# A change to a kernel

A Trainium2 kernel in raw Bass. Each change is traced through the code before it is run; then its result is given, and at the end why.

## The inputs

The reference program's inputs, by name, type and shape:

~~~text
r_item_emb_d128: float32 [2048, 128]
r_item_id: int32 [2048]
r_likes_level: int32 [2048]
r_views_level: int32 [2048]
r_item_seq: int32 [2048, 50]
L0_rec_item_table: float32 [91718, 128]
L0_rec_cate_table: float32 [11, 128]
L0_rec_mm_w: float32 [128, 128]
L0_rec_mm_b: float32 [128]
L0_rec_mm_ln_g: float32 [128]
L0_rec_mm_ln_b: float32 [128]
L0_rec_aw1: float32 [512, 64]
L0_rec_ab1: float32 [64]
L0_rec_aw2: float32 [64, 1]
L0_rec_ab2: float32 [1]
L0_rec_se_w1: float32 [5, 2]
L0_rec_se_b1: float32 [2]
L0_rec_se_w2: float32 [2, 5]
L0_rec_se_b2: float32 [5]
L0_rec_bil_W: float32 [4, 128, 128]
L0_rec_cross_K: float32 [2, 1920, 1920]
L0_rec_cross_bias: float32 [2, 1920]
L0_rec_w1: float32 [1920, 512]
L0_rec_b1: float32 [512]
L0_rec_ln1g: float32 [512]
L0_rec_ln1b: float32 [512]
L0_rec_w2: float32 [512, 256]
L0_rec_b2: float32 [256]
L0_rec_ln2g: float32 [256]
L0_rec_ln2b: float32 [256]
L0_rec_w3: float32 [256, 1]
L0_rec_b3: float32 [1]
~~~

## The kernel

This version passes the check below. Parts that the changes do not touch are left out, as marked.

~~~python
from contextlib import ExitStack
import concourse.bass as bass
from concourse import mybir
ALU = mybir.AluOpType
ACT = mybir.ActivationFunctionType
AX = mybir.AxisListType
F32 = mybir.dt.float32
F32R = mybir.dt.float32r
I32 = mybir.dt.int32
P = 128
EMB = 128
SEQ = 50
HID = 64
# ... lines 14 to 19 stand in the diff
NB = TPC * P
GRP = 10
SUB = 5
NG = SEQ // GRP
KG = 5
UNITS = FEATS // KG
H1 = 512
H2 = 256
# ... lines 28 to 33 stand in the diff
MASKED = -1.0e9
DMA = 16
ROWS = {}
_at = 0
for _name, _n in (("mm_b", EMB), ("mm_g", EMB), ("mm_lb", EMB), ("ab1", HID), ("aw2", HID), ("b1", H1),
                  ("b2", H2), ("se_w1", 2 * FIELDS), ("se_b1", 2), ("se_w2", 2 * FIELDS), ("se_b2", FIELDS),
# ... lines 40 to 50 left out
BLOCKS = 2 * FEATS * UNITS
STREAM = BLOCKS + FEATS
STEPS = 2 * FEATS
# ... lines 54 to 60 left out
        self.layer, self.n = (None, None) if chunk is None else divmod(k, FEATS)
# ... lines 62 to 65 left out
def make_plan():
# ... lines 67 to 74 left out
    for c in range(1, CHUNKS):
        at = open_steps + STEPS * (c - 1)
        where += [[at + k for k in ks] for ks in GROUP_STEPS[TILES[c]]]
    for t, ks in enumerate(where):
        for g, k in enumerate(ks):
            plan[k].grp = plan[k + 1].open = plan[k + 2].summed = (t, g)
        s, last = ks[0], ks[-1]
        plan[s - 3].aim = plan[s - 2].swing = plan[s - 1].share = plan[s].neg = t
        plan[max(s - 5, 0)].fetch = t
        plan[last + 2].fold = plan[last + 3].gate = plan[last + 4].lift = plan[last + 5].pair = t
# ... lines 85 to 103 stand in the diff
def build(nc, idx_d, table_d, cate_d, embT_d, rows_d, cols_d, mmw_d, aw1_d, bil_d, kx_d, w1_d, w2_d, out_d, ntiles):
    assert sum(TILES) == ntiles
# ... lines 106 to 111 stand in the diff
            return ctx.enter_context(nc.semaphore(name))
        dnn_d = nc.dram_tensor("dnn_scratch", (FEATS, P, ntiles, P), F32, kind="Internal").ap()
        img_d = nc.dram_tensor("img_scratch", (ntiles, P, EMB), F32, kind="Internal").ap()
        xps = ps("xps", [P, BANKS + 1, 512])
        FCB = BANKS
        mps = xps[:, FCB, :]
        aps = ps("aps", [P, 2 * 512])
        tps = aps[:, 0:SUB * P]
        gps = aps[:, SUB * P:(SUB + 1) * P]
# ... lines 121 to 133 stand in the diff
        teT = sb("teT", [P, 2, SUB * P])
        hidT = teT[:, 0, :]
        idx_all = sb("idx_all", [P, ntiles, SEQ + 3], I32)
        S = sb("S", [P, SBUFS, FIELDS, EMB])
# ... lines 138 to 148 left out
        cb = tiny[:, 0:2]
# ... lines 150 to 164 left out
        dn = sb("dn", [P, TPC * H1 // P, P])
# ... lines 166 to 180 left out
        bil = sb("bil", [P, 4, EMB])
# ... lines 182 to 191 left out
        def col(name, k, n=1):
            a, _ = COLS[name]
            return cols[:, a + k:a + k + n]
# ... lines 195 to 210 left out
        raw_landed = [sem(f"raw_landed{i}") for i in range(RING)]
        raw_free = sem("raw_free")
        split_free = sem("split_free")
# ... lines 214 to 226 stand in the diff
        tp_ready = sem("tp_ready")
        tp_free = sem("tp_free")
# ... lines 229 to 236 left out
        sum_done = sem("sum_done")
        scaled = sem("scaled")
# ... lines 239 to 253 left out
        dn_full = sem("dn_full")
# ... lines 255 to 263 left out
        res_ready = sem("res_ready")
        out_stored = sem("out_stored")
# ... lines 266 to 277 stand in the diff
            return e[:, g * GRP + 2 * s + u, :]
        block = ctx.enter_context(nc.Block())
        @block.sync
        def _(sp):
            sp.dma_start(idx_all[:], idx_d).then_inc(idx_in, DMA)
            sp.dma_start(dn[:].rearrange("p f b -> p (f b)"), embT_d).then_inc(img_in, DMA)
            sp.dma_start(mmw, mmw_d).then_inc(img_in, DMA)
            sp.dma_start(img_rows.rearrange("p q n -> p (q n)"), rows_d[:, 0:IMG_ROWS]).then_inc(img_in, DMA)
            sp.dma_start(rows[:], rows_d[:, IMG_ROWS:NROWS]).then_inc(consts_in, DMA)
            sp.dma_start(cols[:], cols_d).then_inc(consts_in, DMA)
# ... lines 288 to 306 stand in the diff
        @block.gpsimd
        def _(pool):
# ... lines 309 to 312 left out
            pool.wait_ge(idx_in, DMA)
            def gather(dst, table, t, s, landed):
                nc.gpsimd.indirect_dma_start(
                    out=dst, out_offset=None, in_=table,
                    in_offset=bass.IndirectOffsetOnAxis(ap=idx_all[:, t, s:s + 1], axis=0),
                ).then_inc(landed, DMA)
# ... lines 319 to 334 left out
        def _(pe):
            mm = nc.tensor.matmul
            def images():
                pe.wait_ge(img_in, 3 * DMA)
                for t in range(ntiles):
                    last = mm(xps[:, t // 4, (t % 4) * P:(t % 4 + 1) * P], dn[:, t, :], mmw, start=True, stop=True)
                last.then_inc(img_mm, 1)
            def transposes(t, g, u, swing=False):
                if u == 0:
                    pe.wait_ge(e_landed[g], (t + 1) * (DMA * GRP))
                pe.wait_ge(tp_free, 1).then_inc(tp_free, -1)
                for s in range(SUB):
                    last = nc.tensor.transpose(tps[:, s * P:(s + 1) * P], e_sub(g, u, s), ident[:])
                if swing:
                    pe.wait_ge(tgt_ready, 1).then_inc(tgt_ready, -1)
                    last = nc.tensor.transpose(gps, tgt[:], ident[:])
                last.then_inc(tp_ready, 1)
# ... lines 352 to 355 left out
            def hidden():
                pe.wait_ge(te_ready, 2).then_inc(te_ready, -2)
                pe.wait_ge(hps_free, 1).then_inc(hps_free, -1)
                for a, b in ((0, 512), (512, SUB * P)):
                    for u in range(2):
                        last = mm(hsum[u * HID:(u + 1) * HID, a:b], A12[:], eT[:, u, a:b], start=True, stop=False)
                    if b == SUB * P:
                        last.then_inc(eT_free, 2)
                    for u in range(2):
                        last = mm(hsum[u * HID:(u + 1) * HID, a:b], A3[:], teT[:, u, a:b], start=False, stop=True)
                last.then_inc(h_ready, 1)
            def score():
                pe.wait_ge(hid_ready, 1).then_inc(hid_ready, -1)
                for s in range(SUB):
                    last = mm(hscore[:, 2 * s:2 * s + 2], hidT[:, s * P:(s + 1) * P], col("aw2h", 0, 2), start=True, stop=True)
                last.then_inc(score_ready, 1)
            def head_share(t):
# ... lines 373 to 375 left out
                mm(mps[:, P:2 * P], A02[:], tT[:, par, :], start=True, stop=True)
                mm(mps[:, 2 * P:2 * P + 1], tT[:, par, :], avec[:], start=True, stop=True).then_inc(m_ready, 1)
            def tail_turn(t):
                pe.wait_ge(se_ready, 1).then_inc(se_ready, -1)
                pe.wait_ge(tp_free, 1).then_inc(tp_free, -1)
# ... lines 381 to 393 stand in the diff
                if kg == 0:
                    pe.wait_ge(bank_free, 1).then_inc(bank_free, -1)
                pe.wait_ge(w_ready, 1).then_inc(w_ready, -1)
                for i in range(KG):
                    k = kg * KG + i
                    if n == 0:
                        pe.wait_ge(x_ready, 1).then_inc(x_ready, -1)
                    wh, wl = Wh[:, kg, i * P:(i + 1) * P], Wl[:, kg, i * P:(i + 1) * P]
                    m0 = mm(out, wh, Xh[:, k, 0:nb], start=(k == 0), stop=False)
# ... lines 403 to 415 stand in the diff
                    pe.wait_ge(x_ready, 1).then_inc(x_ready, -1)
                    s = k % RING
                    for b in tiles:
                        if k == 0 and b < BANKS:
                            pe.wait_ge(bank_free, 1).then_inc(bank_free, -1)
                        elif k == 0:
                            pe.wait_ge(bank4_free, 1).then_inc(bank4_free, -1)
                        out = xps[:, b, :]
                        xh, xl = X0h[:, k, b * P:(b + 1) * P], X0l[:, k, b * P:(b + 1) * P]
                        m0 = mm(out, xh, Wh[:, s, 0:H1], start=(k == 0), stop=False)
# ... lines 426 to 436 stand in the diff
            def fc_turn1(j, bank=FCB):
                pe.wait_ge(h1n_ready, 1).then_inc(h1n_ready, -1)
                if bank == FCB:
                    pe.wait_ge(bank4_free, 1).then_inc(bank4_free, -1)
                for k in range(H1 // P):
                    last = nc.tensor.transpose(xps[:, bank, k * P:(k + 1) * P], h1[:, j, k * P:(k + 1) * P], ident[:])
                last.then_inc(fT_ready, 1)
            def fc_w2(j, bank=FCB):
# ... lines 445 to 447 left out
                for k in range(H1 // P):
                    last = mm(xps[:, bank, 0:H2], h1_T(j)[:, k, :], w2[:, k, :], start=(k == 0), stop=(k == H1 // P - 1))
                last.then_inc(fmm_ready, 1)
            def fc_turn2(pair, bank=FCB):
# ... lines 452 to 454 left out
                for k in range(H2 // P):
                    for i in range(2):
                        at = (2 * k + i) * P
                        last = nc.tensor.transpose(xps[:, bank, at:at + P], h2(2 * pair + i)[:, k * P:(k + 1) * P], ident[:])
                last.then_inc(fT_ready, 1)
            def fc_w3(T):
                pe.wait_ge(g_ready, T // 2).then_inc(g_ready, -(T // 2))
                pe.wait_ge(bank4_free, 1).then_inc(bank4_free, -1)
                for j in range(T):
                    for k in range(H2 // P):
                        last = mm(mps[:, j:j + 1], g2T(j // 2, k)[:, j % 2, :], col("w3", k), start=(k == 0),
                                  stop=(k == H2 // P - 1))
                last.then_inc(fmm_ready, 1)
            def opening_step(p):
# ... lines 469 to 476 left out
                if p.grp:
                    transposes(*p.grp, 1, p.swing is not None)
                elif p.swing is not None:
                    head_turn()
# ... lines 481 to 487 stand in the diff
                if T and 2 <= k < T + 2:
                    fc_turn1(k - 2)
                if T and k == T + 3:
                    fc_turn2(0)
                if p.lift is not None:
                    tail_turn(p.lift)
# ... lines 494 to 500 left out
                if p.grp:
                    transposes(*p.grp, 1, p.swing is not None)
                elif p.swing is not None:
# ... lines 504 to 506 left out
                products(p.chunk, p.layer, p.n, 2)
                if T and 2 <= k < T + 2:
                    fc_w2(k - 2)
                if T > 2 and k == T + 3:
                    fc_turn2(1)
# ... lines 512 to 518 stand in the diff
            for p in opening:
                if p.lift == 0:
                    pe.wait_ge(late_in, 2 * DMA)
                opening_step(p)
            for c in range(CHUNKS):
# ... lines 524 to 526 left out
            T = TILES[-1]
# ... lines 528 to 537 left out
            nc.tensor.transpose(xps[0:ntiles, FCB, 0:P], probs[:, :], ident[:]).then_inc(probsT_ready, 1)
        @block.scalar
        def _(act):
            af = nc.scalar.activation
            def done(ins):
                link(act, act_done, ins)
            def images():
                act.wait_ge(img_var, 1).then_inc(img_var, -1)
                af(img_sd, img_mv[:, :, 1], ACT.Sqrt, bias=eps[:]).then_inc(img_sd_ready, 1)
                act.wait_ge(img_norm, 1).then_inc(img_norm, -1)
                flat = dn[:].rearrange("p t n -> p (t n)")
                af(flat, flat, ACT.Gelu).then_inc(img_gelu, 1)
                act.wait_ge(img_gelu, 1).then_inc(img_gelu, -1)
                act.dma_start(img_d.rearrange("t p n -> p t n"), dn[:]).then_inc(img_stored, DMA)
                act.wait_ge(img_stored, DMA)
            def head_fetch(t):
                b = t % SBUFS
                act.dma_start(S[:, b, 3, :], img_d[t]).then_inc(img_landed[b], DMA)
# ... lines 556 to 569 left out
            def exps(g):
# ... lines 571 to 573 left out
                done(af(pw[:], sc[:, g, :], ACT.Exp, bias=nmax[:, g:g + 1], accum_out=gsum[:, g:g + 1]))
                act.sem_inc(p_ready, 1)
            def weigh(g, part):
                for s in part:
                    x = e[:, g * GRP + s, :]
                    last = af(x, x, ACT.Copy, scale=pw[:, s:s + 1])
                if s == GRP - 1:
                    last.then_inc(weighed, 1)
            def tail_gate():
# ... lines 583 to 615 stand in the diff
            def fc_sd(T):
                act.wait_ge(fvar_ready, 1).then_inc(fvar_ready, -1)
                af(fsd[:, 0:T], fmv[:, 0:T, 1], ACT.Sqrt, bias=eps[:]).then_inc(fsd_ready, 1)
            def fc_gelu1(j, bank=FCB):
                act.wait_ge(fT_ready, 1).then_inc(fT_ready, -1)
                for k in range(H1 // P):
                    last = af(h1_T(j)[:, k, :], xps[:, bank, k * P:(k + 1) * P], ACT.Gelu, scale=col("g1", k), bias=col("lb1", k))
                done(last)
# ... lines 624 to 626 left out
            def fc_gelu2(pair, bank=FCB):
                act.wait_ge(fT_ready, 1).then_inc(fT_ready, -1)
                for k in range(H2 // P):
                    last = af(g2T(pair, k), xps[:, bank, 2 * k * P:2 * (k + 1) * P].rearrange("p (t b) -> p t b", t=2),
                              ACT.Gelu, scale=col("g2", k), bias=col("lb2", k))
                done(last)
                if bank == FCB:
# ... lines 634 to 641 stand in the diff
                if p.summed:
                    weigh(p.summed[1], range(WEIGH_SPLIT, GRP))
                if p.gate is not None:
                    tail_gate()
                if p.lift is not None:
                    tail_copy(p.lift)
                if p.grp:
                    copy_eT(0)
# ... lines 650 to 663 stand in the diff
                    head_fetch(p.fetch)
                if T > 2 and k == T + 4:
# ... lines 666 to 668 left out
                if p.layer and p.n == 0:
                    x_hi(c, 0, FEATS - 1)
                if p.gate is not None:
# ... lines 672 to 688 left out
                if p.n:
                    x_hi(c, p.layer, p.n - 1)
# ... lines 691 to 695 left out
            def w1_stage(c):
                for k in range(FEATS):
# ... lines 698 to 704 stand in the diff
            act.sem_inc(eT_free, 2)
            act.wait_ge(consts_ok, 1).then_inc(consts_ok, -1)
# ... lines 707 to 715 stand in the diff
                w1_stage(c)
            T = TILES[-1]
# ... lines 718 to 724 left out
            af(probs[:], logits[:], ACT.Exp, scale=-1.0).then_inc(lexp_ready, 1)
        @block.vector
        def _(dve):
            v = nc.vector
            def done(ins):
                link(dve, dve_done, ins)
            def images():
# ... lines 732 to 736 left out
                for t in range(ntiles):
                    last = v.bn_stats(img_stats[:, t, :], dn[:, t, :])
                done(last)
                for t in range(ntiles):
                    last = v.bn_aggr(img_mv[:, t, :], img_stats[:, t, :])
                last.then_inc(img_var, 1)
                dve.wait_ge(img_sd_ready, 1).then_inc(img_sd_ready, -1)
                done(v.reciprocal(img_sd, img_sd))
                for t in range(ntiles):
                    last = v.tensor_scalar(dn[:, t, :], dn[:, t, :], img_mv[:, t, 0:1], img_sd[:, t:t + 1],
# ... lines 747 to 749 left out
                v.tensor_tensor(dn[:], dn[:], wide(2), ALU.add).then_inc(img_norm, 1)
            def head_aim(t):
                par, b = t % 2, t % SBUFS
                dve.wait_ge(img_landed[b], (t // SBUFS + 1) * DMA)
                dve.wait_ge(feat_landed[b], (t // SBUFS + 1) * (3 * DMA))
# ... lines 755 to 764 left out
            def times_target(t, u):
                par = t % 2
                dve.wait_ge(eT_ready, 1).then_inc(eT_ready, -1)
                v.tensor_tensor(teT[:, u, :].rearrange("p (s b) -> p s b", s=SUB), eT[:, u, :].rearrange("p (s b) -> p s b", s=SUB),
                                tT[:, par:par + 1, :].to_broadcast([P, SUB, P]), ALU.mult).then_inc(te_ready, 1)
# ... lines 770 to 774 left out
            def softmax_max(t, g):
# ... lines 776 to 784 left out
                v.tensor_scalar(nmax[:, g:g + 1], gmax[:], -1.0, before, ALU.mult, ALU.min).then_inc(sc_ready, 1)
# ... lines 786 to 794 left out
            def history_sum(g, out, a, b, n):
                at = g * GRP
                x = e[:, at + a:at + a + n, :]
                v.tensor_tensor(x if out is None else out, x if out is None else e[:, at + a, :],
                                e[:, at + b:at + b + n, :] if out is None else e[:, at + b, :], ALU.add).then_inc(hist_done, 1)
# ... lines 800 to 819 left out
            def tail_fold(t):
# ... lines 821 to 831 left out
                done(v.tensor_tensor(se10[:].rearrange("p (f j) -> p f j", j=2),
                                     se2[:].rearrange("p (o j) -> p o j", o=1).to_broadcast([P, FIELDS, 2]), w2v, ALU.mult))
                done(v.tensor_reduce(g5[:], se10[:].rearrange("p (f j) -> p f j", j=2), AX.X, ALU.add))
                done(v.tensor_tensor(g5[:], g5[:], row("se_b2"), ALU.add))
                dve.sem_inc(gate_ready, 1)
            def tail_gate_apply(t):
                b = t % SBUFS
                dve.wait_ge(gexp_ready, 1).then_inc(gexp_ready, -1)
                done(v.tensor_scalar(g5[:], g5[:], 1.0, None, ALU.add))
                done(v.reciprocal(g5[:], g5[:]))
# ... lines 842 to 866 stand in the diff
            def w_out():
                dve.wait_ge(lo_done, 1).then_inc(lo_done, -1)
                dve.sem_inc(w_ready, 1)
                dve.sem_inc(raw_free, 1)
            def r_lo(c, k):
                rs = raw_slot["r", c, k]
                dve.wait_ge(hi_done, 1).then_inc(hi_done, -1)
                done(v.tensor_tensor(X0l[:, k, 0:span(c)], raw[:, rs, 0:span(c)], X0h[:, k, 0:span(c)].bitcast(F32), ALU.subtract))
# ... lines 875 to 907 stand in the diff
                done(v.bn_aggr(fmv[:, j, :], fstats[:]))
# ... lines 909 to 911 left out
            def fc_norm(j, x):
                return v.tensor_scalar(x, x, fmv[:, j, 0:1], frstd[:, j:j + 1], ALU.subtract, ALU.mult)
# ... lines 914 to 931 left out
            def h1_bias(b):
                done(v.tensor_tensor(h1[:, b, :], xps[:, b, :], row("b1"), ALU.add))
                dve.sem_inc(bank_free if b < BANKS else bank4_free, 1)
            def h1_rest(c):
                dve.wait_ge(mm_done, 1).then_inc(mm_done, -1)
                for b in range(1, TILES[c]):
                    h1_bias(b)
                if TILES[c] < BANKS:
                    dve.sem_inc(bank_free, BANKS - TILES[c])
            def opening_step(p):
                if p.neg is not None:
                    head_neg(p.neg)
                if p.summed:
                    history(*p.summed)
# ... lines 946 to 952 stand in the diff
                    times_target(p.grp[0], 0)
                    times_target(p.grp[0], 1)
                if p.gate is not None:
                    tail_gate_apply(p.gate)
                if p.fold is not None:
# ... lines 958 to 969 stand in the diff
                    x_sum(c, prev[2])
# ... lines 971 to 977 left out
                if p.neg is not None:
# ... lines 979 to 989 left out
                unit_out(c, 3 * k + 1)
# ... lines 991 to 997 stand in the diff
                    times_target(p.grp[0], 0)
# ... lines 999 to 1004 left out
                if p.gate is not None:
# ... lines 1006 to 1022 left out
            def w1_stage(c):
                for k in range(FEATS):
                    if k == 0:
                        x_sum(c, FEATS - 1)
                        x_scale(c, 1, FEATS - 1)
                        x_end(c, 1, FEATS - 1)
                    if k == FEATS - 1:
                        dve.wait_ge(mm_done, 1).then_inc(mm_done, -1)
                        h1_bias(0)
                    unit(c, BLOCKS + k)
# ... lines 1033 to 1039 stand in the diff
            dve.sem_inc(bank4_free, 1)
            dve.sem_inc(hps_free, 1)
            done(v.memset(eps[:], EPS))
            dve.wait_ge(consts_in, (NCONST - 1) * DMA)
            done(v.tensor_tensor(A02[:, 0:HID], aw1[:, 0, :], aw1[:, 2, :], ALU.add))
            done(v.tensor_copy(A02[:, HID:2 * HID], A02[:, 0:HID]))
            part = xnew[:, 4 * HID:5 * HID]
            done(v.tensor_tensor(part, A02[:, 0:HID], row("aw2"), ALU.mult))
            done(v.tensor_reduce(avec[:], part, AX.X, ALU.add))
            done(v.tensor_tensor(part, row("ab1"), row("aw2"), ALU.mult))
            done(v.tensor_reduce(aconst[:], part, AX.X, ALU.add))
            done(v.tensor_tensor(aconst[:], aconst[:], row("ab2"), ALU.add))
            done(v.tensor_copy(A3[:], aw1[:, 3, :]))
            done(v.tensor_tensor(A12[:], aw1[:, 1, :], aw1[:, 2, :], ALU.subtract))
            done(v.tensor_scalar(col("cb", 0, FEATS), col("cb", 0, FEATS), 1.0, None, ALU.add))
            dve.sem_inc(consts_ok, 2)
            dve.wait_ge(idx_in, DMA)
# ... lines 1057 to 1066 stand in the diff
                    step(p)
                w1_stage(c)
            c, T = CHUNKS - 1, TILES[-1]
            fc_stats(0, h1[:, 0, :])
            dve.wait_ge(mm_done, 1).then_inc(mm_done, -1)
# ... lines 1072 to 1074 left out
            if T < BANKS:
                dve.sem_inc(bank_free, BANKS - T)
# ... lines 1077 to 1092 left out
def kernel(**inputs):
# ... lines 1094 to 1125 left out
    for name, a in host.items():
        a = np.ascontiguousarray(a)
        arrays[f"in_{name}"] = a
        args.append(nc.dram_tensor(f"in_{name}", a.shape, mybir.dt.from_np(a.dtype), kind="ExternalInput").ap())
# ... lines 1130 to 1133 left out
~~~

## The check

Each version is built for the chip and then run in the instruction-level simulator with its race detector on. The run must end, and the outputs must be finite and agree with the reference within bounds. A version can fail by a data race, a semaphore race, a deadlock, NaN or inf, wrong values, a read of memory that it has not written, or a refusal by the build. The simulator fills memory that was never written with NaN and refuses most reads of bytes that still belong to an earlier tile. The race detector takes semaphore waits and drains, with what follows from them, as order. Queue order serves between TensorE's matmuls and transposes, except in the row-tile case below; on another engine it does not order a compute instruction's write after an earlier compute instruction's read, whatever the distance. It also counts as data races, when nothing orders them, two engines on one PSUM bank and 32-partition quadrant, reads included; two matmuls from different row tiles of one tiling mode into one bank and quadrant; and two Pool instructions in which different Q7 cores both read or both write the same 16 partitions, the cores being counted from each operand's start partition. A wait on an engine's compute instruction covers its earlier compute instructions. Most reads of SBUF or PSUM bytes last written under another tensor's name are refused, padding included.

## Change 1, to the kernel above

~~~diff
--- before.py
+++ after.py
@@ -14,6 +14,7 @@
 FIELDS = 5
 FEATS = FIELDS + FIELDS * (FIELDS - 1) // 2
 TILES = (2, 4, 4, 4, 2)
+PLAIN = (0, 4)
 CHUNKS = len(TILES)
 BASE = tuple(sum(TILES[:c]) for c in range(CHUNKS))
 TPC = max(TILES)
@@ -28,6 +29,7 @@
 RING = 3
 SBUFS = 3
 BANKS = 3
+FSLOTS = 6
 EPS = 1e-5
 WEIGH_SPLIT = 4
 LEAST = -3.0e38
@@ -85,19 +87,40 @@
         if t >= SBUFS:
             assert max(s - 5, 0) > where[t - SBUFS][-1] + 4
     return plan[:open_steps], [plan[open_steps + STEPS * c:open_steps + STEPS * (c + 1)] for c in range(CHUNKS)]
+def next_rows(c, k):
+    n = c + 1
+    if n == CHUNKS:
+        return []
+    if n in PLAIN:
+        return [("x", n, k // KG - 1)] if k and k % KG == 0 else []
+    items = [("w", n, k - (FEATS - 2))] if k >= FEATS - 2 else []
+    if k:
+        items.append(("r", n, k - 1))
+    if k == FEATS - 1:
+        items.append(("r", n, k))
+    return items
 def load_order():
-    order = [("w", 0), ("w", 1)]
+    order = []
     for c in range(CHUNKS):
-        if c:
-            order.append(("r", c, FEATS - 1))
         for b in range(STREAM):
-            w = c * STREAM + b
-            if w + 2 < CHUNKS * STREAM:
-                order.append(("w", w + 2))
-            k = b - BLOCKS
-            if k > 0 and c + 1 < CHUNKS:
-                order.append(("r", c + 1, k - 1))
+            if c in PLAIN:
+                order.append(("f", c, b))
+                if c and b == 4:
+                    order.append(("x", c, UNITS - 1))
+                k = b - BLOCKS - FSLOTS + 1
+            else:
+                if b + 2 < STREAM:
+                    order.append(("w", c, b + 2))
+                k = b - BLOCKS
+            if k >= 0:
+                order += next_rows(c, k)
+        if c in PLAIN:
+            for k in range(FEATS - FSLOTS + 1, FEATS):
+                order += next_rows(c, k)
     return order
+def ahead(c, b):
+    c, b = (c, b + 2) if b + 2 < STREAM else (c + 1, b + 2 - STREAM)
+    return None if c == CHUNKS or c in PLAIN else (c, b)
 def link(eng, sem, ins):
     ins.then_inc(sem, 1)
     eng.wait_ge(sem, 1).then_inc(sem, -1)
@@ -106,6 +129,11 @@
     with ExitStack() as ctx:
         def sb(name, shape, dt=F32):
             return ctx.enter_context(nc.sbuf_tensor(name, shape, dt))
+        def sb_twice(name, shape):
+            at = -(-nc.sbuf_base // 32) * 32
+            rounded = sb(name, shape, F32R)
+            assert nc.sbuf_base == at + 4 * shape[1] * shape[2]
+            return rounded, nc.alloc_sbuf_tensor_at(name + "f", shape, F32, offset=at)
         def ps(name, shape):
             return ctx.enter_context(nc.psum_tensor(name, shape, F32))
         def sem(name):
@@ -121,13 +149,13 @@
         hps = ps("hps", [P, 2 * 512])
         hsum = hps[:, 0:SUB * P]
         hscore = hps[:, SUB * P:SUB * P + GRP]
-        X0h = sb("X0h", [P, FEATS, NB], F32R)
+        X0h, X0f = sb_twice("X0h", [P, FEATS, NB])
         X0l = sb("X0l", [P, FEATS, NB], F32R)
-        X1h = sb("X1h", [P, FEATS, NB], F32R)
+        X1h, X1f = sb_twice("X1h", [P, FEATS, NB])
         X1l = sb("X1l", [P, FEATS, NB], F32R)
         raw = sb("raw", [P, RING, KG * P])
-        Wh = sb("Wh", [P, RING, KG * P], F32R)
-        Wl = sb("Wl", [P, RING, KG * P], F32R)
+        Wh, Whf = sb_twice("Wh", [P, RING, KG * P])
+        Wl, Wlf = sb_twice("Wl", [P, RING, KG * P])
         xnew = sb("xnew", [P, NB])
         e = sb("e", [P, NG * GRP, EMB])
         eT = sb("eT", [P, 2, SUB * P])
@@ -214,13 +242,15 @@
         hi_done = sem("hi_done")
         w_ready = sem("w_ready")
         x_ready = sem("x_ready")
+        x_landed = [sem(f"x_landed{u}") for u in range(UNITS)]
+        f_landed = [sem(f"f_landed{i}") for i in range(FSLOTS + RING)]
+        f_free = sem("f_free")
         x0_free = sem("x0_free")
         bank_free = sem("bank_free")
         mm_done = sem("mm_done")
         xnew_ready = sem("xnew_ready")
         xhi_done = sem("xhi_done")
         dnn_stored = sem("dnn_stored")
-        dn_free = sem("dn_free")
         feat_landed = [sem(f"feat_landed{i}") for i in range(SBUFS)]
         e_landed = [sem(f"e_landed{i}") for i in range(NG)]
         S_free = sem("S_free")
@@ -266,12 +296,28 @@
         NCONST = 4
         opening, chunks = make_plan()
         order = load_order()
-        raw_slot = {item: i % RING for i, item in enumerate(order)}
-        TOTAL = CHUNKS * STREAM
-        def width(w):
-            return KG * P if w % STREAM < BLOCKS else H1
-        def split_slot(w):
-            return w % RING
+        ring = [item for item in order if item[0] in "wr" or (item[0] == "f" and item[1] and item[2] < RING)]
+        raw_slot = {item: i % RING for i, item in enumerate(ring)}
+        def width(b):
+            return KG * P if b < BLOCKS else H1
+        def split_slot(b):
+            return b % RING
+        def plain_slot(c, b):
+            if c == 0:
+                return (b + FSLOTS // 2) % FSLOTS
+            at = b % (FSLOTS + RING)
+            return FSLOTS + raw_slot["f", c, at] if at < RING else at - RING
+        def plain_block(c, b):
+            i = plain_slot(c, b)
+            if i >= FSLOTS:
+                return raw[:, i - FSLOTS, :]
+            return (Wlf if i % 2 else Whf)[:, i // 2, :]
+        def plain_x(layer, k, a, b):
+            return (X1f if layer else X0f)[:, k, a:b]
+        def tail_out(t, a, b):
+            if t < TILES[0]:
+                return X0f[:, a:b, t * P:(t + 1) * P]
+            return dn[:, a:b, :]
         def span(c):
             return TILES[c] * P
         def e_sub(g, u, s):
@@ -288,19 +334,35 @@
             sp.dma_start(aw1, aw1_d.rearrange("(q p) n -> p q n", p=P)).then_inc(consts_in, DMA)
             sp.dma_start(bil[:], bil_d.rearrange("i d e -> d i e")).then_inc(late_in, DMA)
             sp.dma_start(w2[:], w2_d.rearrange("(k p) n -> p k n", p=P)).then_inc(late_in, DMA)
-            for item in order:
-                slot = raw_slot[item]
-                sp.wait_ge(raw_free, 1).then_inc(raw_free, -1)
-                if item[0] == "w":
-                    c, b = divmod(item[1], STREAM)
-                    src = kx_d[b] if b < BLOCKS else w1_d[(b - BLOCKS) * P:(b - BLOCKS + 1) * P, :]
-                    sp.dma_start(raw[:, slot, 0:width(item[1])], src).then_inc(raw_landed[slot], DMA)
+            for kind, c, i in order:
+                src = None
+                if kind in "wf":
+                    src = kx_d[i] if i < BLOCKS else w1_d[(i - BLOCKS) * P:(i - BLOCKS + 1) * P, :]
+                if kind == "w":
+                    slot = raw_slot["w", c, i]
+                    sp.wait_ge(raw_free, 1).then_inc(raw_free, -1)
+                    sp.dma_start(raw[:, slot, 0:width(i)], src).then_inc(raw_landed[slot], DMA)
+                elif kind == "f":
+                    if c and i < RING:
+                        sp.wait_ge(raw_free, 1).then_inc(raw_free, -1)
+                    elif c or i >= FSLOTS:
+                        sp.wait_ge(f_free, 1).then_inc(f_free, -1)
+                    sp.dma_start(plain_block(c, i)[:, 0:width(i)], src).then_inc(f_landed[plain_slot(c, i)], DMA)
+                elif kind == "r":
+                    slot = raw_slot["r", c, i]
+                    sp.wait_ge(raw_free, 1).then_inc(raw_free, -1)
+                    if i == 0:
+                        sp.wait_ge(dnn_stored, DMA * (BASE[c] + TILES[c] - TILES[0]))
+                    src = dnn_d[i, :, BASE[c]:BASE[c] + TILES[c], :].rearrange("p t b -> p (t b)")
+                    sp.dma_start(raw[:, slot, 0:span(c)], src).then_inc(raw_landed[slot], DMA)
                 else:
-                    c, k = item[1:]
-                    if k == 0:
+                    if i == 0:
                         sp.wait_ge(dnn_stored, DMA * (BASE[c] + TILES[c] - TILES[0]))
-                    src = dnn_d[k, :, BASE[c]:BASE[c] + TILES[c], :].rearrange("p t b -> p (t b)")
-                    sp.dma_start(raw[:, slot, 0:span(c)], src).then_inc(raw_landed[slot], DMA)
+                    sp.wait_ge(x0_free, 1).then_inc(x0_free, -1)
+                    dst = X0f[:, i * KG:(i + 1) * KG, 0:span(c)].rearrange("p k (t b) -> p k t b", b=P)
+                    for k in range(KG):
+                        src = dnn_d[i * KG + k, :, BASE[c]:BASE[c] + TILES[c], :]
+                        sp.dma_start(dst[:, k], src).then_inc(x_landed[i], DMA)
             sp.wait_ge(res_ready, 1).then_inc(res_ready, -1)
             sp.dma_start(out_d, tgt[0:ntiles, :]).then_inc(out_stored, DMA)
             sp.wait_ge(out_stored, DMA)
@@ -381,13 +443,63 @@
                 for f in range(FIELDS):
                     last = nc.tensor.transpose(tps[:, f * P:(f + 1) * P], S[:, t % SBUFS, f, :], ident[:])
                 last.then_inc(tp_ready, 1)
-            def tail_bilinear():
+            def tail_bilinear(t):
                 pe.wait_ge(seT_ready, 1).then_inc(seT_ready, -1)
                 pe.wait_ge(bank4_free, 1).then_inc(bank4_free, -1)
                 for i in range(4):
-                    last = mm(mps[:, i * P:(i + 1) * P], bil[:, i, :], dn[:, i, :], start=True, stop=True)
+                    last = mm(mps[:, i * P:(i + 1) * P], bil[:, i, :], tail_out(t, i, i + 1)[:, 0, :], start=True, stop=True)
                 last.then_inc(m_ready, 1)
+            def plain_products(c, layer, n, kg):
+                nb, b = span(c), (layer * FEATS + n) * UNITS + kg
+                out = xps[:, n % BANKS, 0:nb]
+                if kg == 0:
+                    pe.wait_ge(bank_free, 1).then_inc(bank_free, -1)
+                pe.wait_ge(f_landed[plain_slot(c, b)], DMA).then_inc(f_landed[plain_slot(c, b)], -DMA)
+                rows_in = c and layer == 0
+                if rows_in and n == 0:
+                    pe.wait_ge(x_landed[kg], KG * DMA)
+                w = plain_block(c, b)
+                for i in range(KG):
+                    k = kg * KG + i
+                    if n == 0 and not rows_in:
+                        pe.wait_ge(x_ready, 1).then_inc(x_ready, -1)
+                    last = mm(out, w[:, i * P:(i + 1) * P], plain_x(layer, k, 0, nb), start=(k == 0), stop=(k == FEATS - 1))
+                    if i == 0:
+                        plain_freed(last, c, b - 1)
+                if kg == UNITS - 1:
+                    last.then_inc(mm_done, 1)
+            def plain_freed(ins, c, b):
+                if c and b < 0:
+                    ins.then_inc(f_free, 2)
+                elif b >= 0 and b + (FSLOTS + RING if c else FSLOTS) < STREAM:
+                    ins.then_inc(f_free, 1)
+            def plain_w1(c):
+                T = TILES[c]
+                assert T <= BANKS
+                for k in range(FEATS):
+                    b = BLOCKS + k
+                    pe.wait_ge(f_landed[plain_slot(c, b)], DMA).then_inc(f_landed[plain_slot(c, b)], -DMA)
+                    pe.wait_ge(x_ready, 1).then_inc(x_ready, -1)
+                    for j in range(T):
+                        if k == 0:
+                            pe.wait_ge(bank_free, 1).then_inc(bank_free, -1)
+                        last = mm(xps[:, j, :], plain_x(0, k, j * P, (j + 1) * P), plain_block(c, b)[:, 0:H1],
+                                  start=(k == 0), stop=(k == FEATS - 1))
+                        if j == 0:
+                            plain_freed(last, c, b - 1)
+                            if c + 1 < CHUNKS and b in (STREAM - 4, STREAM - 2):
+                                last.then_inc(split_free, 1)
+                            if k == FEATS - 1:
+                                last.then_inc(mm_done, 1)
+                        if j == T - 1 and c + 1 < CHUNKS and k + 1 < FEATS:
+                            last.then_inc(x0_free, 1)
+                last.then_inc(mm_done, 1)
+                for j in range(T, BANKS):
+                    pe.wait_ge(bank_free, 1).then_inc(bank_free, -1)
             def products(c, layer, n, kg):
+                if c in PLAIN:
+                    return plain_products(c, layer, n, kg)
+                b = (layer * FEATS + n) * UNITS + kg
                 Xh, Xl = (X0h, X0l) if layer == 0 else (X1h, X1l)
                 nb = span(c)
                 out = xps[:, n % BANKS, 0:nb]
@@ -403,13 +515,17 @@
                     m1 = mm(out, wh, Xl[:, k, 0:nb], start=False, stop=False)
                     m2 = mm(out, wl, Xh[:, k, 0:nb], start=False, stop=(k == FEATS - 1))
                     if i == 0:
-                        m0.then_inc(split_free, 1)
+                        if ahead(c, b):
+                            m0.then_inc(split_free, 1)
                         if c and layer == 0 and n == 0 and kg == 0:
                             m1.then_inc(x0_free, 1)
                 if kg == UNITS - 1:
                     m2.then_inc(mm_done, 1)
             def w1_products(c):
+                if c in PLAIN:
+                    return plain_w1(c)
                 T = TILES[c]
+                plain_next = c + 1 in PLAIN
                 tiles = [b for b in (0, 1, 3, 2) if b < T]
                 for k in range(FEATS):
                     pe.wait_ge(w_ready, 1).then_inc(w_ready, -1)
@@ -426,11 +542,16 @@
                         m1 = mm(out, xh, Wl[:, s, 0:H1], start=False, stop=False)
                         m2 = mm(out, xl, Wh[:, s, 0:H1], start=False, stop=(k == FEATS - 1))
                         if b == 0:
-                            m0.then_inc(split_free, 1)
-                            if c + 1 < CHUNKS and k:
+                            if ahead(c, BLOCKS + k):
+                                m0.then_inc(split_free, 1)
+                            elif plain_next:
+                                m0.then_inc(f_free, 2)
+                            if k and (k % KG == 0 or not plain_next):
                                 m1.then_inc(x0_free, 1)
                             if k == FEATS - 1:
                                 m2.then_inc(mm_done, 1)
+                if plain_next:
+                    m1.then_inc(x0_free, 1)
                 m2.then_inc(mm_done, 1)
                 for b in range(T, BANKS):
                     pe.wait_ge(bank_free, 1).then_inc(bank_free, -1)
@@ -481,7 +602,7 @@
                 if p.share is not None:
                     head_share(p.share)
                 if p.lift is not None:
-                    tail_bilinear()
+                    tail_bilinear(p.lift)
             def step(p):
                 T, k = p.fc, p.k
                 products(p.chunk, p.layer, p.n, 0)
@@ -512,7 +633,7 @@
                 if p.share is not None:
                     head_share(p.share)
                 if p.lift is not None:
-                    tail_bilinear()
+                    tail_bilinear(p.lift)
             images()
             pe.wait_ge(ident_ok, 1)
             pe.wait_ge(consts_ok, 1)
@@ -583,33 +704,29 @@
                 act.wait_ge(gate_ready, 1).then_inc(gate_ready, -1)
                 af(g5[:], g5[:], ACT.Exp, scale=-1.0).then_inc(gexp_ready, 1)
             def tail_copy(t):
-                if 0 < t <= TILES[0]:
-                    act.wait_ge(dn_free, 1).then_inc(dn_free, -1)
-                elif t:
+                if t > TILES[0]:
                     act.wait_ge(dnn_stored, DMA * (t - TILES[0]))
                 act.wait_ge(tp_ready, 1).then_inc(tp_ready, -1)
-                done(af(dn[:, 0:FIELDS, :].rearrange("p s b -> p (s b)"), tps, ACT.Copy))
+                done(af(tail_out(t, 0, FIELDS), tps.rearrange("p (s b) -> p s b", b=P), ACT.Copy))
                 act.sem_inc(tp_free, 1)
                 act.sem_inc(S_free, 1)
                 act.sem_inc(seT_ready, 1)
             def tail_store(t):
                 act.wait_ge(dn_full, 1).then_inc(dn_full, -1)
                 act.dma_start(dnn_d[:, :, t, :].rearrange("f p b -> p f b"), dn[:, 0:FEATS, :]).then_inc(dnn_stored, DMA)
-            def tail_hi(j):
-                act.wait_ge(dn_full, 1).then_inc(dn_full, -1)
-                af(X0h[:, :, j * P:(j + 1) * P], dn[:, 0:FEATS, :], ACT.Copy).then_inc(hi_done, 1)
-            def w_hi(w):
-                rs, n = raw_slot["w", w], width(w)
+            def w_hi(c, b):
+                rs, n = raw_slot["w", c, b], width(b)
                 act.wait_ge(raw_landed[rs], DMA).then_inc(raw_landed[rs], -DMA)
-                if w > 1:
-                    act.wait_ge(split_free, 1).then_inc(split_free, -1)
-                af(Wh[:, split_slot(w), 0:n], raw[:, rs, 0:n], ACT.Copy).then_inc(hi_done, 1)
+                act.wait_ge(split_free, 1).then_inc(split_free, -1)
+                af(Wh[:, split_slot(b), 0:n], raw[:, rs, 0:n], ACT.Copy).then_inc(hi_done, 1)
             def r_hi(c, k):
                 rs = raw_slot["r", c, k]
                 act.wait_ge(raw_landed[rs], DMA).then_inc(raw_landed[rs], -DMA)
                 act.wait_ge(x0_free, 1).then_inc(x0_free, -1)
                 af(X0h[:, k, 0:span(c)], raw[:, rs, 0:span(c)], ACT.Copy).then_inc(hi_done, 1)
             def x_hi(c, layer, n):
+                if c in PLAIN:
+                    return
                 act.wait_ge(xnew_ready, 1).then_inc(xnew_ready, -1)
                 Xh = X1h if layer == 0 else X0h
                 af(Xh[:, n, 0:span(c)], xnew[:, 0:span(c)], ACT.Copy).then_inc(xhi_done, 1)
@@ -634,8 +751,8 @@
                     act.sem_inc(bank4_free, 1)
                 act.sem_inc(g_ready, 1)
             def unit(c, b):
-                if c * STREAM + b + 2 < TOTAL:
-                    w_hi(c * STREAM + b + 2)
+                if ahead(c, b):
+                    w_hi(*ahead(c, b))
             def opening_step(p):
                 if p.fetch is not None:
                     head_fetch(p.fetch)
@@ -650,14 +767,12 @@
                     copy_eT(1, p.swing)
                 elif p.swing is not None:
                     copy_tT(p.swing)
-                if p.pair is not None:
-                    tail_hi(p.pair)
                 if p.open:
                     exps(p.open[1])
                     weigh(p.open[1], range(0, WEIGH_SPLIT))
             def step(p):
                 c, k, T = p.chunk, p.k, p.fc
-                if c and k == 0:
+                if c and c not in PLAIN and k == 0:
                     r_hi(c, FEATS - 1)
                 unit(c, 3 * k)
                 if p.fetch is not None:
@@ -698,7 +813,7 @@
                     unit(c, BLOCKS + k)
                     if k == 0:
                         x_hi(c, 1, FEATS - 1)
-                    if c + 1 < CHUNKS and k:
+                    if c + 1 < CHUNKS and c + 1 not in PLAIN and k:
                         r_hi(c + 1, k - 1)
             act.sem_inc(S_free, SBUFS)
             act.sem_inc(tp_free, 1)
@@ -707,9 +822,6 @@
             images()
             for p in opening:
                 opening_step(p)
-                if p.k == 6:
-                    w_hi(0)
-                    w_hi(1)
             for c in range(CHUNKS):
                 for p in chunks[c]:
                     step(p)
@@ -842,25 +954,21 @@
                 done(v.tensor_tensor(S[:, b, :, :], S[:, b, :, :],
                                      g5[:].rearrange("p (f o) -> p f o", o=1).to_broadcast([P, FIELDS, EMB]), ALU.mult))
                 dve.sem_inc(se_ready, 1)
-            def tail_pairs():
+            def tail_pairs(t):
                 dve.wait_ge(m_ready, 1).then_inc(m_ready, -1)
                 at = FIELDS
                 for i in range(4):
                     n = FIELDS - 1 - i
-                    v.tensor_tensor(dn[:, at:at + n, :], dn[:, i + 1:FIELDS, :],
+                    v.tensor_tensor(tail_out(t, at, at + n), tail_out(t, i + 1, FIELDS),
                                     mps[:, i * P:(i + 1) * P].rearrange("p (o b) -> p o b", o=1).to_broadcast([P, n, P]),
                                     ALU.mult).then_inc(dve_done, 1)
                     at += n
                 dve.wait_ge(dve_done, 4).then_inc(dve_done, -4)
                 dve.sem_inc(bank4_free, 1)
-                dve.sem_inc(dn_full, 1)
-            def tail_lo(j):
-                dve.wait_ge(hi_done, 1).then_inc(hi_done, -1)
-                hi = X0h[:, :, j * P:(j + 1) * P].bitcast(F32)
-                done(v.tensor_tensor(X0l[:, :, j * P:(j + 1) * P], dn[:, 0:FEATS, :], hi, ALU.subtract))
-                dve.sem_inc(dn_free, 1)
-            def w_lo(w):
-                rs, slot, n = raw_slot["w", w], split_slot(w), width(w)
+                if t >= TILES[0]:
+                    dve.sem_inc(dn_full, 1)
+            def w_lo(c, b):
+                rs, slot, n = raw_slot["w", c, b], split_slot(b), width(b)
                 dve.wait_ge(hi_done, 1).then_inc(hi_done, -1)
                 v.tensor_tensor(Wl[:, slot, 0:n], raw[:, rs, 0:n], Wh[:, slot, 0:n].bitcast(F32),
                                 ALU.subtract).then_inc(lo_done, 1)
@@ -875,33 +983,46 @@
                 dve.sem_inc(x_ready, 1)
                 dve.sem_inc(raw_free, 1)
             def x_sum(c, n):
+                if c in PLAIN:
+                    return
                 nb = span(c)
                 v.tensor_tensor(xnew[:, 0:nb], X0h[:, n, 0:nb].bitcast(F32), X0l[:, n, 0:nb].bitcast(F32), ALU.add).then_inc(sum_done, 1)
             def x_scale(c, layer, n):
                 nb = span(c)
-                dve.wait_ge(sum_done, 1).then_inc(sum_done, -1)
+                if c in PLAIN:
+                    out, x0 = xnew[:, 0:nb] if layer else plain_x(1, n, 0, nb), plain_x(0, n, 0, nb)
+                else:
+                    out, x0 = xnew[:, 0:nb], xnew[:, 0:nb]
+                    dve.wait_ge(sum_done, 1).then_inc(sum_done, -1)
                 dve.wait_ge(mm_done, 1).then_inc(mm_done, -1)
-                v.scalar_tensor_tensor(out=xnew[:, 0:nb], in0=xps[:, n % BANKS, 0:nb], scalar=col("cb", layer * FEATS + n),
-                                       in1=xnew[:, 0:nb], op0=ALU.add, op1=ALU.mult).then_inc(scaled, 1)
+                v.scalar_tensor_tensor(out=out, in0=xps[:, n % BANKS, 0:nb], scalar=col("cb", layer * FEATS + n),
+                                       in1=x0, op0=ALU.add, op1=ALU.mult).then_inc(scaled, 1)
             def x_end(c, layer, n):
                 nb = span(c)
                 dve.wait_ge(scaled, 1).then_inc(scaled, -1)
                 dve.sem_inc(bank_free, 1)
+                if c in PLAIN:
+                    if layer == 1:
+                        done(v.tensor_tensor(plain_x(0, n, 0, nb), xnew[:, 0:nb], plain_x(1, n, 0, nb), ALU.add))
+                    dve.sem_inc(x_ready, 1)
+                    return
                 if layer == 1:
                     done(v.tensor_tensor(xnew[:, 0:nb], xnew[:, 0:nb], X1h[:, n, 0:nb].bitcast(F32), ALU.add))
                     done(v.tensor_tensor(xnew[:, 0:nb], xnew[:, 0:nb], X1l[:, n, 0:nb].bitcast(F32), ALU.add))
                 dve.sem_inc(xnew_ready, 1)
             def x_lo(c, layer, n):
+                if c in PLAIN:
+                    return
                 nb = span(c)
                 Xh, Xl = (X1h, X1l) if layer == 0 else (X0h, X0l)
                 dve.wait_ge(xhi_done, 1).then_inc(xhi_done, -1)
                 done(v.tensor_tensor(Xl[:, n, 0:nb], xnew[:, 0:nb], Xh[:, n, 0:nb].bitcast(F32), ALU.subtract))
                 dve.sem_inc(x_ready, 1)
             def unit(c, b):
-                if c * STREAM + b + 2 < TOTAL:
-                    w_lo(c * STREAM + b + 2)
+                if ahead(c, b):
+                    w_lo(*ahead(c, b))
             def unit_out(c, b):
-                if c * STREAM + b + 2 < TOTAL:
+                if ahead(c, b):
                     w_out()
             def fc_stats(j, x):
                 done(v.bn_stats(fstats[:], x))
@@ -946,7 +1067,7 @@
                 if p.open:
                     hidden_max(p.open[0])
                 if p.pair is not None:
-                    tail_pairs()
+                    tail_pairs(p.pair)
                 if p.open:
                     softmax_max(*p.open)
                 if p.grp:
@@ -958,12 +1079,10 @@
                     tail_fold(p.fold)
                 if p.aim is not None:
                     head_aim(p.aim)
-                if p.pair is not None:
-                    tail_lo(p.pair)
             def step(p):
                 c, k, T = p.chunk, p.k, p.fc
                 prev = (c, p.layer, p.n - 1) if p.n else (c, 0, FEATS - 1) if p.layer else None
-                if c and k == 0:
+                if c and c not in PLAIN and k == 0:
                     r_lo(c, FEATS - 1)
                 unit(c, 3 * k)
                 if prev:
@@ -991,7 +1110,7 @@
                 if p.layer and p.n == 0:
                     x_lo(*prev)
                 if p.pair is not None:
-                    tail_pairs()
+                    tail_pairs(p.pair)
                 if p.open:
                     softmax_max(*p.open)
                 if p.grp:
@@ -1033,7 +1152,7 @@
                     unit_out(c, BLOCKS + k)
                     if k == 0:
                         x_lo(c, 1, FEATS - 1)
-                    if c + 1 < CHUNKS and k:
+                    if c + 1 < CHUNKS and c + 1 not in PLAIN and k:
                         r_lo(c + 1, k - 1)
             dve.sem_inc(raw_free, RING)
             dve.sem_inc(bank_free, BANKS)
@@ -1057,10 +1176,6 @@
             images()
             for p in opening:
                 opening_step(p)
-                if p.k == 6:
-                    for w in range(2):
-                        w_lo(w)
-                        w_out()
             dve.sem_inc(x_ready, FEATS)
             for c in range(CHUNKS):
                 for p in chunks[c]:
~~~

### Trace

**Step 1. Inventory, in diff order.**
- `PLAIN=(0,4)`, `FSLOTS=6`.
- `next_rows`, `load_order`, `ahead`: new load sequence.
- `sb_twice`: F32 aliases X0f, X1f, Whf, Wlf over X0h, X1h, Wh, Wl.
- Semaphores: `x_landed[3]`, `f_landed[9]`, `f_free` added; `dn_free` dropped.
- `raw_slot`, `plain_slot`, `plain_block`, `plain_x`, `tail_out`: addressing.
- sync queue: kinds w, f, r, x; waits on `raw_free`, `f_free`, `x0_free`, `dnn_stored`.
- PE: `tail_bilinear(t)`, `plain_products`, `plain_freed`, `plain_w1`; conditional `split_free`, `x0_free`, `f_free` in the split paths.
- ACT: `tail_copy` writes `tail_out`; `tail_hi` and the opening `w_hi` calls go; `x_hi` returns early.
- DVE: `tail_pairs(t)`, `tail_lo` gone, `x_sum/x_scale/x_end/x_lo` get plain branches, opening `w_lo/w_out` gone.

**Step 2. Load order against consumers.** FEATS=15, UNITS=3, BLOCKS=90, STREAM=105. Chunk 0 gives f0..f95, f96, r(1,0), ..., f104, r(1,8), then r9, r10, r11, w(1,0), r12, w(1,1), r13, r14. ACT in `w1_stage(0)`: `ahead(0,103)=(1,0)` at k=13, then `r_hi(1,12)`; k=14 gives w1, r13; chunk 1 begins with r14, then w2. The sequences agree. Chunk 3 gives x(4,0) after w97, x(4,1) after w102, then f(4,0..4), x(4,2), f(4,5). No w item is emitted for chunk 4, and `ahead(3,103)` is None on both engines.

**Step 3. Are W slots freed before chunk 1's split overwrites them?** Chunk 0 uses slot (b+3)%6: b=99 is Whf[0], 100 Wlf[0], 101 Whf[1], 102 Wlf[1], 103 Whf[2], 104 Wlf[2]. w(1,0) needs 99 and 100 finished; its token is on the first matmul of b=101 (STREAM-4). w(1,1) needs 101 and 102; its token is on b=103. w(1,2) takes m0 of chunk 1 block 0, after 104. Matmuls complete in program order per the Trainium skill's TensorE page, so each token covers the reads. `split_free` supply: 2+105+105+103=315; waits: 3*105=315.

**Step 4. `f_free`.** Chunk 0: waits for b=6..104, 99; increments for b+6<105, 99. Chunk 4: waits for b=3..104, 102; increments 2 (k=13, block 102 done, slots 0,1), 2 (k=14, slots 2,3), 2 (block 0 of chunk 4, slots 4,5), plus 96 for b+9<105, total 102. f(4,3) goes to slot 0 and f(4,8) to slot 5, the order in which they are freed. f(4,9) goes back to raw after block 0 is freed.

**Step 5. Raw ring.** Ring items are 315 w, 45 r and 3 f. Tokens: 3 initial plus 360 from `w_out`/`r_lo`, which equals 363 waits. Both increments follow `lo_done` or `done`, and ACT's read precedes through `hi_done`. Each `f_landed` is decremented by PE before `f_free` lets the same slot load again, so no two DMAs share a count.

**Step 6. Can sync block on an r item that PE must pass first?** r(1,3) follows f99 and needs `r_lo(1,0)`, which needs `x0_free` from PE k=0, block 90. r(1,8) follows f104 and needs `r_lo(1,5)`, PE k=5. DVE at k=14 waits `mm_done` from block 104, already issued before r(1,8). r(1,0) waits `dnn_stored` for 4 tiles, f96 having been issued; those stores belong to the chunk's steps, blocks below 90. No cycle.

**Step 7. `x0_free`.** `plain_w1` gives 14 (k=0..13), and chunk 1's block 0 m1 the fifteenth for r14. Chunk 3 gives k=5, k=10 and the final m1: three, for x(4,0), x(4,1), x(4,2). Does m2 still read X0h then? m2 reads `xl`, which is X0l; m1 is the last X0h reader. Could sync take ACT's token? It reaches x(4,0) only after raw_free tokens that follow `r_hi(3,14)` through DVE. Closed.
x(4,0) waits 14*16 on `dnn_stored`: tiles 2..15. Each x item has five DMAs of [P,2,128]; PE waits 5*16, the full sum.

**Step 8. `x_ready`.** Chunk 0: 15 after the opening, 15 from layer 0, 15 from layer 1; PE takes 15 at n=0 of each layer and 15 in w1. Chunk 4: `rows_in` skips the first 15 and no r_lo supplies them. Balanced. Chunk 1's tokens come after `x_end(0,1,14)` at k=0, so w1 k=14 is covered.

**Step 9. Plain arithmetic.** Layer 0: X1f[n] = (xps+cb)*X0f[n], cb carrying the +1. Layer 1: xnew = (xps+cb)*X0f[n], then `plain_x(0,n) = xnew + X1f[n]`. X0f[n] is overwritten after `scaled` was waited and after `mm_done` of a layer 1 product, past every layer 0 matmul. The xnew read is closed by `done`. `x_end` releases the bank after `scaled`. The instruction has one PSUM input, legal.

**Step 10. Removed dn waits.** Tiles 0 and 1 write X0f at columns t*128, disjoint. Tile 2 writes dn with no wait: previous accesses are the image phase, whose store ACT waited with `img_stored`. Tile 3 waits 16. `dn_full` comes only for t>=2; `tail_hi`, its opening consumer, is gone. ACT's X0f write reaches DVE through `seT_ready` and `m_ready`; DVE then gives `x_ready` 15.

**Step 11. Alias names.** Chunk 0 reads X0f written by the opening as X0f. Chunk 1 reads X0h after r_hi at span 512 under X0h. Chunk 4 reads X0f 0:256 after the x DMAs, X1f after `x_scale`, Whf/Wlf/raw after f; w1 blocks read 0:512, as loaded. 30720 and 7680 bytes are multiples of 32, consistent with the assert. Do the early f loads hit scratch views over Wh/Wl? The definitions of `mmw` and `img_rows` are left out; not guessed. The Trainium skill does not say how the allocator treats an alias.

**Step 12. Several increments on one matmul?** `plain_w1` j=0: f_free for b<=99, split_free at 101 and 103, mm_done at 104; never two. j=1: x0_free for k<=13, mm_done at 14. Chunk 3's last m1 gets one. `mm_done` stays at two per w1 stage and the spare bank wait for T=2 remains.

**Step 13. Weighing.** Every token sum balances and each reused W slot has a covering matmul. The riskiest new access is the x DMA into X0f while chunk 3's w1 matmuls run; `if k and (k % KG == 0 or not plain_next)` on m1, with the closing `m1.then_inc(x0_free, 1)`, orders it. What remains is the unseen scratch views and the alias allocation. The forecast is a pass.

Verdict before the run: it passes the check (chance of passing: 82 in 100).

### Result

The version passed the check.

## Why change 1 passed

A near version deadlocked:

~~~text
DeadlockException: Deadlock detected!
simulate(): machine quiescent with 5 timeline(s) still parked — deadlock:
  Core 0: SP is stuck at I-1217 (EventSemaphore, just before kernel.py:350): f_free (Sem138) is 0 and must be >= 1. Everything found on this core that adds to it has run; PE I-13186 (Matmult, kernel.py:484) is the last in program order.
  Core 0: PE is stuck at I-13212 (EventSemaphore, just before kernel.py:484): f_landed1 (Sem130) is 0 and must be >= 16. SP I-1218 (DMACopy, kernel.py:350) would add 16, but comes 1 instruction after I-1217, where SP is stuck.
[cut]
~~~

From that version to this one:

~~~diff
--- before.py
+++ after.py
@@ -470,5 +470,7 @@
                     last.then_inc(mm_done, 1)
             def plain_freed(ins, c, b):
-                if b >= 0 and b + (FSLOTS + RING if c else FSLOTS) < STREAM:
+                if c and b < 0:
+                    ins.then_inc(f_free, 2)
+                elif b >= 0 and b + (FSLOTS + RING if c else FSLOTS) < STREAM:
                     ins.then_inc(f_free, 1)
             def plain_w1(c):
~~~

The easiest place to break is `f_free` in chunk 4, where a plain chunk takes over Wh and Wl from split chunk 3. The sync queue waits once for each block b=3 to 104, 102 waits. Chunk 3's last two w1 blocks give 2+2 through `m0.then_inc(f_free, 2)`, which frees slots 0 to 3. Slots 4 and 5, `Whf[2]` and `Wlf[2]`, are held by block 104 of chunk 3. They are freed by the first matmul of chunk 4, through `if c and b < 0: ins.then_inc(f_free, 2)`. `plain_freed` then adds 96 more, for blocks 0 to 95, since b+9<105. The sum is 102.

The near version lacks that branch, so only 100 increments exist. The 100th wait is for block 102, and the load of block 103 blocks for ever. Block 103 has 103%9=4, which is slot 1. The message shows exactly this: SP is parked on `f_free` at 0, and PE waits for `f_landed1`, which the very next SP instruction would feed. All increments have run, so it is a shortage of tokens and not an order cycle. The rule comes from the code's own counting semaphores and is confirmed by the message. What the chip would do is not run.

The trace in hindsight. Step 4 decided it: 102 waits against 2+2+2+96, with block 0 of chunk 4 named as the source of the last pair, exactly the pair the near version lacks. The recounts of `split_free` (315), the raw ring (363) and `x0_free` (3 for chunk 4) also hold. Step 13 ranked the x DMA into X0f as the riskiest access; the near run shows that the `f_free` handover can break too. Step 11 rested on the left-out definitions of `mmw` and `img_rows` and on how the allocator treats an alias; the pass settles both for the simulator's check only.

To carry over. When a buffer pool passes from one loading scheme to another that uses a different semaphore, count the waits of the new scheme against its steady increments plus the handover increments, and name which instruction frees each slot the old scheme still holds.
